# One graph network layer with attention over edges and layer normalisation

A Trainium2 kernel in raw Bass, and a series of changes to it. Each change is traced through the code, then its result is given.

The kernel works on 49 groups of four 128-edge tiles, beside 49 dense blocks of 2048 node rows. In the first phase the Pool queue gathers sender rows into `hs`. PE transposes them and multiplies them with weights into PSUM, and ScalarE and VectorE turn the results into records that SP stores in `rec_d`, while VectorE also runs a sorting network over the edges. For the second phase Pool gathers receiver rows into `hk` and sorted records into `rr`, PE computes scores and weighted sums, VectorE does the segmented softmax with ScalarE's exponentials, and the normalised rows are scattered to `out`. Every engine runs its own unrolled stream, and counting semaphores, in rings for the gathers, order the streams.

## The inputs

The reference program's inputs, by name, type and shape:

~~~text
x: float32 [100000, 128]
src: int32 [25000]
dst: int32 [25000]
edge_attr_3: float32 [25000, 3]
edge_weight1: float32 [25000, 1]
node_vec: float32 [100000]
L0_gnn_W1: float32 [260, 128]
L0_gnn_b1: float32 [128]
L0_gnn_W2: float32 [128, 128]
L0_gnn_b2: float32 [128]
L0_gnn_W3: float32 [128, 1]
L0_gnn_b3: float32 [1]
L0_gnn_Wv: float32 [128, 128]
~~~

## The kernel

This version passes the check below. Parts that the changes do not touch are left out, as marked.

~~~python
from contextlib import ExitStack
import concourse.bass as bass
from concourse import mybir
F32 = mybir.dt.float32
BF16 = mybir.dt.bfloat16
I32 = mybir.dt.int32
ALU = mybir.AluOpType
ACT = mybir.ActivationFunctionType
P = 128
N = 100000
E = 25000
H = 128
TPG = 4
GE = TPG * P
G = -(-E // GE)
EP = G * GE
T = G * TPG
XW = H + 1
RW = 2 * H
BR = 16
BN = P * BR
NB = -(-N // BN)
LASTROW = N - BN
HS_RING, EF_RING, REC_RING, R_RING, X_RING = 6, 4, 3, 12, 4
HK_SEMS, SC_SEMS, Y_SEMS, FAR_RING = 16, 8, 4, 4
ACT_ROWS = 13
BATCH = 4
BT = BATCH * TPG
NBATCH = -(-G // BATCH)
Z_LAG, M_LAG = 9, 8
LAST_STEP = 64
SORTW = 256
SROWS = EP // SORTW
PADV = 3.0e38
HALFN, POSB, NEGB = 50000, 37200, 62799
IDBITS = 15
SORT_STEPS = "s" * 91 + "f" + "s" * 6 + "f" + "s" * 8 + "f" + "s" * 7 + "f" + "s" * 8 + "ffsfs"
SORT_FIRST, SORT_EACH = 8, 3
STEPS = 13
EPS_LN = 1e-5
EPS_DEN = 1e-12
FAR = -1.0e38
SKIP = float(1 << 20)
MAGIC = float(0x5F3759DF)
FLAT = (T + BT) * P
assert SROWS * SORTW == EP and T <= SORTW and EP < 1 << IDBITS and SROWS < P
assert (HALFN - POSB) >> 8 > 0 and NEGB < 255 << 8 and N - POSB < 255 << 8 and (NEGB - HALFN + 1) >> 8 > 0
def sort_plan():
    plan, flips, at = [], [], 0
    while at < len(SORT_STEPS):
        n = 0
        while at + n < len(SORT_STEPS) and n < (SORT_FIRST if len(plan) < 2 else SORT_EACH):
            n += 1
            if SORT_STEPS[at + n - 1] == "f":
                flips.append(len(plan))
                break
        plan.append(n)
        at += n
    return plan, flips
SORT_PLAN, FLIP_TURNS = sort_plan()
TABLE_TURN = len(SORT_PLAN)
HK_FROM = TABLE_TURN + 1
LEAD = 8
REST = 20
B0 = G + 1
assert TABLE_TURN + 1 < G and len(FLIP_TURNS) == 7
def dense_plan():
    first = [1 + 3 * j for j in range(16)]
    return first + [B0 + (k * 9) // 8 for k in range(NB - len(first))]
DSTEP = dense_plan()
SC_FROM = DSTEP[-1] - B0 + 5
def pool_plan():
    order = []
    for g in range(G):
        order.append(("hs", g))
        if g >= HK_FROM:
            order.append(("hk", g - HK_FROM))
    hk, r, sc = G - HK_FROM, 0, 0
    while hk < LEAD:
        order.append(("hk", hk))
        hk += 1
    while r < G or sc < G:
        if r < G:
            order.append(("r", r))
            r += 1
        if hk < G:
            order.append(("hk", hk))
            hk += 1
        elif sc < G and r >= min(SC_FROM, G):
            order.append(("sc", sc))
            sc += 1
    return order
def group_tiles(b):
    return min(BT, T - b * BT)
def gnn_kernel(nc, x, xw, snd_nat, rcv_nat, id_nat, signs, iota, ef_flat, w1, b1, w2, b2, w3, b3, wv, eye, out):
    rec_d = nc.dram_tensor("rec_d", (EP, RW), F32).ap()
    ef_d = nc.dram_tensor("ef_d", (36, EP), BF16).ap()
    far_d = nc.dram_tensor("far_d", (1, FLAT + P), BF16).ap()
    cont_d = nc.dram_tensor("cont_d", (1, FLAT + P), BF16).ap()
    fixi_d = nc.dram_tensor("fixi_d", (1, T), F32).ap()
    fara_d = nc.dram_tensor("fara_d", (1, T), F32).ap()
    part_d = nc.dram_tensor("part_d", (4, NBATCH * BT), F32).ap()
    yf_d = nc.dram_tensor("yf_d", (T, H), F32).ap()
    yl_d = nc.dram_tensor("yl_d", (T, H), F32).ap()
    with ExitStack() as ctx:
        def sb(name, shape, dt=F32):
            return ctx.enter_context(nc.sbuf_tensor(name, shape, dt))
        def sem(name):
            return ctx.enter_context(nc.semaphore(name))
        ident = sb("ident", [P, P])
        ident16 = sb("ident16", [P, P], BF16)
        w1a = sb("w1a", [P, H])
        wsv = sb("wsv", [P, RW])
        w2s = sb("w2s", [P, H])
        wz = sb("wz", [P, 2 * BT - 1])
# ... lines 116 to 123 left out
        fixi = sb("fixi", [P, 2], I32)
        hk = sb("hk", [P, G, TPG, H])
        region = sb("region", [P, R_RING * TPG * RW])
        xin = sb("xin", [P, X_RING, BR, H])
        hkT = sb("hkT", [P, 2, GE])
        x1 = sb("x1", [P, GE])
        x2 = sb("x2", [P, GE])
        m_q = sb("m_q", [P, 2, TPG, P])
        far = sb("far", [BT, FAR_RING, P + 1], BF16)
        cont = sb("cont", [BT, FAR_RING, P], BF16)
        soft = sb("soft", [BT, 6, P])
        acol = sb("acol", [P, 2, BT])
        part4 = sb("part4", [BT, NBATCH, 4])
        dst = sb("dst", [P, BR, 3])
        drs = sb("drs", [P, 2, 2, BR])
        est = sb("est", [P, 2, BT, 3])
        ers = sb("ers", [P, 2, 2, BT])
        cwd = sb("cwd", [P, 3, BR])
        cwe = sb("cwe", [P, 3, BT])
        rr = region[:].rearrange("p (r q w) -> p r q w", r=R_RING, q=TPG)
        at = [0]
        def part(size):
            at[0] += size
            return region[:, at[0] - size:at[0]]
        hs = part(HS_RING * TPG * XW).rearrange("p (r q w) -> p r q w", r=HS_RING, q=TPG)
        hsT = part(2 * GE).rearrange("p (r e) -> p r e", r=2)
        rec = part(REC_RING * TPG * RW).rearrange("p (r q w) -> p r q w", r=REC_RING, q=TPG)
        ef = part(EF_RING * GE // 2).bitcast(BF16).rearrange("p (r e) -> p r e", r=EF_RING)
        sort_a = part(SORTW)
        sort_b = part(SORTW)
        row = {n: part(SORTW) for n in ("key", "id", "next", "neg", "mul", "start", "sidx", "kg", "pos", "seg", "zero")}
        row_i = part(SORTW).bitcast(I32)
        far16 = part(SORTW // 2).bitcast(BF16)
        cont16 = part(SORTW // 2).bitcast(BF16)
        edge = part(32)
        assert at[0] <= R_RING * TPG * RW, at[0]
        hflat = hk[:].rearrange("p g q h -> p (g q h)")
        taken = [0]
        def early(size):
            taken[0] += size
            return hflat[:, taken[0] - size:taken[0]]
        efc = early(4 * T)
        efr = early(4 * T)
        efp = early(6 * T).bitcast(BF16).rearrange("p (n e) -> p n e", n=3)
        wp = early(3 * H // 2).bitcast(BF16).rearrange("p (n h) -> p n h", n=3)
        wc = early(H)
        wr = early(H)
# ... lines 171 to 181 left out
        def late(size):
            used[0] += size
            return xflat[:, used[0] - size:used[0]]
# ... lines 185 to 188 left out
        cy = late(T + 1)
        fe = late(4 * T).rearrange("p (k t) -> p k t", k=4)
        fv = late(T)
        fw = late(T)
        yfix = late(2 * H).rearrange("p (k h) -> p k h", k=2)
        yrow = late(4 * H).rearrange("p (k h) -> p k h", k=4)
        fixf = late(2)
        bank = [ctx.enter_context(nc.psum_tensor(f"bank{n}", [P, GE], F32)) for n in range(8)]
        S = {n: sem(n) for n in (
            "snd_in", "t_in", "w_in", "wz_in", "wp_ready", "w36_in", "efp_ready", "efp_out", "setup", "consts",
            "T_ready", "hsT_ready", "AM_ready", "rec01", "rec23",
            "flip_ready", "flip_done", "tab_ready", "rows_ready", "rows_out", "fix_in",
            "hkT_done", "hkT_ready", "mm1_done", "x1_ready", "mm2_done", "x2_ready", "score_done", "s_taken",
            "d_ready", "p_ready", "alpha_ready", "alphaT_done", "acol_ready", "krow_ready", "m_ready", "z_ready", "y_done",
            "y_stats", "chain_e", "res_ready", "dstats", "chain_d", "norm_a", "norm_d", "dense_written",
            "parts_ready", "parts_out", "fix_ready", "fixT_done", "fexp_ready", "fexp_done", "fixY_ready", "fixY_done",
            "fix_stats", "chain_f", "fix_res", "fix_out")}
        hs_in = [sem(f"hs_in{r}") for r in range(HS_RING)]
        ef_in = [sem(f"ef_in{r}") for r in range(EF_RING)]
        rec_out = [sem(f"rec_out{r}") for r in range(REC_RING)]
        r_in = [sem(f"r_in{r}") for r in range(R_RING)]
        hk_in = [sem(f"hk_in{r}") for r in range(HK_SEMS)]
        far_in = [sem(f"far_in{r}") for r in range(FAR_RING)]
        x_in = [sem(f"x_in{r}") for r in range(X_RING)]
        stored = [sem(f"stored{r}") for r in range(X_RING)]
        y_out = [sem(f"y_out{r}") for r in range(Y_SEMS)]
        scattered = [sem(f"scattered{r}") for r in range(SC_SEMS)]
        block = ctx.enter_context(nc.Block())
        def wait(eng, s, n):
            if n > 0:
                eng.wait_ge(S[s], n)
        def wait_ring(eng, ring, i, per):
            if i >= 0:
                eng.wait_ge(ring[i % len(ring)], (i // len(ring) + 1) * per)
        def pair(j, q):
            return bank[2 + 2 * (j % 2) + q // 2][:].rearrange("p (two w) -> p two w", two=2)
        def blocks(u):
            return [j for j in range(NB) if DSTEP[j] == u]
        def rows_of(j):
            first = min(j * BN, LASTROW)
            return slice(first, first + BN)
        def batch_of(g):
            return g // BATCH
        def batch_end(b):
            return min(b * BATCH + BATCH, G) - 1
        def chain_turn(b):
            return batch_end(b) + Z_LAG + 1
        def res_turn(g):
            return max(chain_turn(batch_of(g)) + 1 + g % BATCH, g + Z_LAG + BATCH + 1)
        @block.sync
        def _(sp):
            sp.dma_start(snd_t[:], snd_nat).then_inc(S["snd_in"], 16)
            for to, frm in ((efc, ef_flat), (rcv_t, rcv_nat), (idrel, id_nat), (sgn, signs),
                            (lane, iota.to_broadcast((P, SORTW))), (wc[0:4], w1[2 * H:, :])):
                sp.dma_start(to, frm).then_inc(S["t_in"], 16)
            for to, frm in ((ident[:], eye), (w1a[:], w1[0:H, :]), (wsv[:, 0:H], w1[H:2 * H, :]), (w2s[:], w2),
                            (wsv[:, H:RW], wv), (bcol[:, 0:1], b1.rearrange("o h -> h o")),
                            (bcol[:, 1:2], b2.rearrange("o h -> h o")), (bcol[:, 2:3], b3.rearrange("o h -> h o"))):
                sp.dma_start(to, frm).then_inc(S["w_in"], 16)
            sp.wait_ge(S["consts"], 1)
            sp.dma_start(wz[:, BT - 1:BT], w3).then_inc(S["wz_in"], 16)
            def load_block(j):
                wait_ring(sp, stored, j - X_RING, 16)
                sp.dma_start(xin[:, j % X_RING], x[rows_of(j), :].rearrange("(p r) h -> p r h", p=P)
                             ).then_inc(x_in[j % X_RING], 16)
            def store_block(j):
                wait(sp, "norm_a", j + 1)
                wait(sp, "norm_d", j + 1)
                if j == NB - 1:
                    wait_ring(sp, stored, j - 1, 16)
                sp.dma_start(out[rows_of(j), :].rearrange("(p r) h -> p r h", p=P), xin[:, j % X_RING]
                             ).then_inc(stored[j % X_RING], 16)
            def dense(u):
                for j in blocks(u - 2):
                    store_block(j)
                for j in blocks(u + 2):
                    load_block(j)
            def load_ef(g):
                wait(sp, "AM_ready", 2 * (g - EF_RING + 1))
                sp.dma_start(ef[0:36, g % EF_RING, :], ef_d[:, g * GE:(g + 1) * GE]).then_inc(ef_in[g % EF_RING], 16)
            for j in blocks(1):
                load_block(j)
            sp.wait_ge(S["wp_ready"], 1)
            for i in range(3):
                for k in range(3):
                    sp.dma_start(w36[12 * i + 4 * k:12 * i + 4 * k + 4, :], wp[0:4, k, :]).then_inc(S["w36_in"], 16)
            sp.wait_ge(S["efp_ready"], 1)
            for i in range(3):
                for k in range(3):
                    sp.dma_start(ef_d[12 * i + 4 * k:12 * i + 4 * k + 4, :].rearrange("f (q e) -> (f q) e", q=32),
                                 efp[:, i, :]).then_inc(S["efp_out"], 16)
            sp.wait_ge(S["efp_out"], 144)
            for g in range(2):
                load_ef(g)
            def write_rec(j):
                wait(sp, "rec01", j + 1)
                wait(sp, "rec23", j + 1)
                sp.dma_start(rec_d[j * GE:(j + 1) * GE, :].rearrange("(q p) w -> p q w", p=P), rec[:, j % REC_RING]
                             ).then_inc(rec_out[j % REC_RING], 16)
            def sorted_rows():
                sp.wait_ge(S["rows_ready"], 1)
                for to, frm in ((far_d, far16), (cont_d, cont16)):
                    sp.dma_start(to[0:1, 0:(SROWS + 1) * SORTW].rearrange("o (r e) -> (o r) e", e=SORTW), frm[0:SROWS + 1, :]
                                 ).then_inc(S["rows_out"], 16)
                for to, k in ((fixi_d, 0), (fara_d, 2)):
                    sp.dma_start(to.rearrange("o (r e) -> (o r) e", e=2), edge[0:SROWS, k:k + 2]).then_inc(S["rows_out"], 16)
            def load_far(b):
                n = group_tiles(b)
                wait(sp, "alpha_ready", b - FAR_RING + 1)
                to, o = far_in[b % FAR_RING], b * BT * P
                sp.dma_start(far[0:n, b % FAR_RING, :], bass.AP(tensor=far_d.tensor, offset=o, ap=[[P, n], [1, P + 1]])).then_inc(to, 16)
                sp.dma_start(cont[0:n, b % FAR_RING, :], bass.AP(tensor=cont_d.tensor, offset=o, ap=[[P, n], [1, P]])).then_inc(to, 16)
            for i in range(B0):
                if 2 <= i:
                    write_rec(i - 2)
                if i + 2 < G:
                    load_ef(i + 2)
                if i == TABLE_TURN:
                    sorted_rows()
                dense(i)
# ... lines 309 to 312 left out
            def store_y(g):
                wait(sp, "y_done", g + 1)
                wait_ring(sp, y_out, g - Y_SEMS, 32)
                for to, p in ((yf_d, 0), (yl_d, P - 1)):
                    sp.dma_start(to[g * TPG:(g + 1) * TPG, :].rearrange("(o q) h -> o q h", o=1), hk[p:p + 1, g]
                                 ).then_inc(y_out[g % Y_SEMS], 16)
            for s in range(LAST_STEP):
                if 0 <= s - Z_LAG - 1 < G:
                    store_y(s - Z_LAG - 1)
                if s % BATCH == 0 and 2 <= s // BATCH < NBATCH:
                    load_far(s // BATCH)
                dense(B0 + s)
                if B0 + s == DSTEP[-1] + 3:
                    for r in range(X_RING):
                        sp.wait_ge(stored[r], 16 * len(range(r, NB, X_RING)))
                    sp.sem_inc(S["dense_written"], 1)
            sp.dma_start(fara, fara_d.to_broadcast((P, T))).then_inc(S["fix_in"], 16)
            for k, (first, n) in enumerate(((0, P), (P, T - P))):
                sp.dma_start(fixf[0:n, k:k + 1], fixi_d[0:1, first:first + n].rearrange("o t -> t o")).then_inc(S["fix_in"], 16)
            sp.wait_ge(S["parts_ready"], 1)
            for k in range(4):
                sp.dma_start(part_d[k:k + 1, :].rearrange("o (b i) -> i (o b)", i=BT), part4[:, :, k],
                             allow_slow_non_contiguous=True).then_inc(S["parts_out"], 16)
            sp.wait_ge(S["parts_out"], 64)
            for k in range(4):
                sp.dma_start(fm[:, k, :], part_d[k:k + 1, 0:T].to_broadcast((P, T))).then_inc(S["fix_in"], 16)
            for r in range(Y_SEMS):
                sp.wait_ge(y_out[r], 32 * len(range(r, G, Y_SEMS)))
            for k, frm in ((0, yf_d), (2, yl_d)):
                sp.dma_start(yrow[:, k, :], frm[0:P, :]).then_inc(S["fix_in"], 16)
                sp.dma_start(yrow[0:T - P, k + 1, :], frm[P:T, :]).then_inc(S["fix_in"], 16)
        @block.gpsimd
        def _(pool):
            def gather(to, frm, index, done):
                pool.indirect_dma_start(out=to, out_offset=None, in_=frm,
                                        in_offset=bass.IndirectOffsetOnAxis(ap=index, axis=0)).then_inc(done, 16)
            def scatter(frm, index, done):
                pool.indirect_dma_start(out=out, out_offset=bass.IndirectOffsetOnAxis(ap=index, axis=0),
                                        in_=frm, in_offset=None, bounds_check=N - 1, oob_is_err=False).then_inc(done, 16)
            def landed(kind, g, short=0):
                ring = {"hs": hs_in, "hk": hk_in, "r": r_in, "sc": scattered}[kind]
                pool.wait_ge(ring[g % len(ring)], (g // len(ring) + 1) * 16 * TPG - 16 * short)
            pool.wait_ge(S["snd_in"], 16)
            plan = pool_plan()
            for n, (kind, g) in enumerate(plan):
                if n % 3 == 0 and 0 < n < len(plan) - REST:
                    landed(*plan[n - 1])
                if kind == "hs":
                    wait(pool, "rec23", g - HS_RING + 1)
                    wait(pool, "rec01", g - HS_RING + 1)
                    for q in range(TPG):
                        t = g * TPG + q
                        gather(hs[:, g % HS_RING, q, :], xw, snd_t[:, t:t + 1], hs_in[g % HS_RING])
                elif kind == "hk":
                    if g == 0:
                        pool.wait_ge(S["tab_ready"], 1)
                        pool.wait_ge(S["efp_out"], 144)
                        pool.wait_ge(S["w36_in"], 144)
                    wait_ring(pool, hk_in, g - HK_SEMS, 16 * TPG)
                    for q in range(TPG):
                        t = g * TPG + q
                        gather(hk[:, g, q, :], x, kg_t[:, t:t + 1], hk_in[g % HK_SEMS])
                elif kind == "r":
                    if g == 0:
                        for r in range(REC_RING):
                            pool.wait_ge(rec_out[r], 16 * len(range(r, G, REC_RING)))
                        pool.wait_ge(S["rows_out"], 64)
                    wait(pool, "z_ready", g - R_RING + 1)
                    for q in range(TPG):
                        t = g * TPG + q
                        gather(rr[:, g % R_RING, q, :], rec_d, id_t[:, t:t + 1], r_in[g % R_RING])
                else:
                    if g == 0:
                        pool.wait_ge(S["dense_written"], 1)
                    wait(pool, "res_ready", g + 1)
                    wait_ring(pool, scattered, g - SC_SEMS, 16 * TPG)
                    for q in range(TPG):
                        t = g * TPG + q
                        scatter(hk[:, g, q, :], sidx_t[:, t:t + 1], scattered[g % SC_SEMS])
            pool.wait_ge(S["fix_res"], 1)
            for k in range(2):
                scatter(yfix[:, k, :], fixi[:, k:k + 1], S["fix_out"])
            for r in range(SC_SEMS):
                pool.wait_ge(scattered[r], 16 * TPG * len(range(r, G, SC_SEMS)))
            pool.wait_ge(S["fix_out"], 32)
        @block.scalar
        def _(act):
            def norm(u, lo, hi):
                for j in blocks(u - 1):
                    if lo == 0:
                        wait(act, "chain_d", (j + 1) * STEPS)
                    for n in range(lo, hi):
                        ins = nc.scalar.activation(xin[:, j % X_RING, n, :], xin[:, j % X_RING, n, :], ACT.Identity,
                                                   bias=drs[:, j % 2, 1, n:n + 1], scale=drs[:, j % 2, 0, n:n + 1])
                    if hi == ACT_ROWS:
                        ins.then_inc(S["norm_a"], 1)
            for i in range(B0):
                if i < G:
                    wait(act, "T_ready", i + 1)
                    wait(act, "AM_ready", 2 * (i - 1))
                    nc.scalar.activation(hsT[:, i % 2, :], bank[i % 2][:], ACT.Copy).then_inc(S["hsT_ready"], 1)
                norm(i, 0, 6)
                if i >= 1:
                    j = i - 1
                    wait_ring(act, rec_out, j - REC_RING, 16)
                    wait(act, "AM_ready", 2 * j + 1)
                    nc.scalar.activation(rec[:, j % REC_RING, 0:2, 0:H], pair(j, 0)[:, :, 0:H], ACT.Copy)
                    for q in range(2):
                        ins = nc.scalar.activation(rec[:, j % REC_RING, q, H:RW], pair(j, 0)[:, q, H:RW], ACT.Identity,
                                                   scale=hs[:, j % HS_RING, q, H:H + 1])
                    ins.then_inc(S["rec01"], 1)
                norm(i, 6, ACT_ROWS)
            for s in range(LAST_STEP):
                if s < G:
                    wait(act, "hkT_done", s + 1)
                    wait(act, "mm1_done", s - 1)
                    nc.scalar.activation(hkT[:, s % 2, :], bank[0][:], ACT.Copy).then_inc(S["hkT_ready"], 1)
                norm(B0 + s, 0, 4)
                if 0 <= s - 2 < G:
                    wait(act, "mm2_done", s - 1)
                    wait(act, "score_done", s - 2)
                    nc.scalar.activation(x2[:], bank[2][:], ACT.Silu, bias=bcol[:, 1:2]).then_inc(S["x2_ready"], 1)
                norm(B0 + s, 4, 8)
                if 0 <= s - 1 < G:
                    wait(act, "mm1_done", s)
                    wait(act, "mm2_done", s - 1)
                    nc.scalar.activation(x1[:], bank[1][:], ACT.Silu, bias=bcol[:, 0:1]).then_inc(S["x1_ready"], 1)
                for b in range(NBATCH):
                    if batch_end(b) + 4 == s:
                        n = group_tiles(b)
                        wait(act, "d_ready", b + 1)
                        nc.scalar.activation(soft[0:n, 3, :], soft[0:n, 2, :], ACT.Exp).then_inc(S["p_ready"], 1)
                norm(B0 + s, 8, ACT_ROWS)
                for g in range(G):
                    if res_turn(g) == s:
                        b = batch_of(g)
                        wait(act, "chain_e", (b + 1) * STEPS)
                        wait_ring(act, y_out, g, 32)
                        for q in range(TPG):
                            n = (g % BATCH) * TPG + q
                            ins = nc.scalar.activation(hk[:, g, q, :], hk[:, g, q, :], ACT.Identity,
                                                       scale=ers[:, b % 2, 0, n:n + 1], bias=ers[:, b % 2, 1, n:n + 1])
                        ins.then_inc(S["res_ready"], 1)
            act.wait_ge(S["fexp_ready"], 1)
            nc.scalar.activation(fe, fe, ACT.Exp).then_inc(S["fexp_done"], 1)
            act.wait_ge(S["chain_f"], STEPS)
            for k in range(2):
                ins = nc.scalar.activation(yfix[:, k, :], yfix[:, k, :], ACT.Identity,
# ... lines 461 to 463 left out
        def _(pe):
            pe.wait_ge(S["w_in"], 128)
            pe.wait_ge(S["wz_in"], 16)
            pe.wait_ge(S["consts"], 2)
            pe.wait_ge(S["w36_in"], 144)
            def flip(n):
                pe.wait_ge(S["flip_ready"], n + 1)
                if n < 4:
                    for h in range(2):
                        ins = pe.transpose(bank[6 + n % 2][:, h * P:(h + 1) * P], sort_b[:, h * P:(h + 1) * P], ident[:])
                elif n == 4:
                    pe.transpose(bank[6][0:1, 0:P], row["key"][:, 0:1], ident[:])
                    ins = pe.transpose(bank[6][0:1, P:2 * P], row["key"][:, SORTW - 1:SORTW], ident[:])
                elif n == 5:
                    pe.transpose(bank[7][:, 0:1], row["neg"][0:1, 0:P], ident[0:1, 0:1])
                    ins = pe.transpose(bank[7][:, 1:2], row["neg"][0:1, P:2 * P], ident[0:1, 0:1])
                else:
                    for k, name in enumerate(("id", "kg", "sidx", "seg")):
                        for h in range(2):
                            o = (k % 2) * T + h * SROWS
                            ins = pe.transpose(bank[6 + k // 2][:, o:o + SROWS], row[name][0:SROWS, h * P:(h + 1) * P],
                                               ident[0:SROWS, 0:SROWS])
                ins.then_inc(S["flip_done"], 1)
            for i in range(B0):
                if i < G:
                    wait_ring(pe, hs_in, i, 16 * TPG)
                    wait(pe, "hsT_ready", i - 1)
                    for q in range(TPG):
                        ins = pe.transpose(bank[i % 2][:, q * P:(q + 1) * P], hs[:, i % HS_RING, q, 0:H], ident[:])
                    ins.then_inc(S["T_ready"], 1)
                if i >= 1:
                    j = i - 1
                    wait(pe, "hsT_ready", j + 1)
                    wait_ring(pe, ef_in, j, 16)
                    wait(pe, "rec01", j - 1)
                    wait(pe, "rec23", j - 1)
                    for q in range(TPG):
                        to = bank[2 + 2 * (j % 2) + q // 2][:, (q % 2) * RW:(q % 2) * RW + RW]
                        pe.matmul(to, hsT[:, j % 2, q * P:(q + 1) * P], wsv[:], start=True, stop=False, skip_group_check=True)
                        ins = pe.matmul(to[:, 0:H], ef[0:36, j % EF_RING, q * P:(q + 1) * P], w36[:], start=False, stop=True,
                                        skip_group_check=True)
                        if q % 2:
                            ins.then_inc(S["AM_ready"], 1)
                for n, turn in enumerate(FLIP_TURNS):
                    if turn == i:
                        flip(n)
            pe.wait_ge(S["rec01"], G)
            pe.wait_ge(S["rec23"], G)
            pe.wait_ge(S["tab_ready"], 1)
            for s in range(LAST_STEP):
                if s < G:
                    wait_ring(pe, hk_in, s, 16 * TPG)
                    wait(pe, "hkT_ready", s)
                    for q in range(TPG):
                        ins = pe.transpose(bank[0][:, q * P:(q + 1) * P], hk[:, s, q, :], ident[:])
                    ins.then_inc(S["hkT_done"], 1)
                g = s - Z_LAG
                if 0 <= g < G:
                    wait(pe, "m_ready", g + 1)
                    wait(pe, "y_done", g - 1)
                    for q in range(TPG):
                        ins = pe.matmul(bank[5 + g % 2][:, q * P:(q + 1) * P], m_q[:, g % 2, q, :], rr[:, g % R_RING, q, H:RW],
                                        start=True, stop=True)
                    ins.then_inc(S["z_ready"], 1)
                g = s - 3
                if 0 <= g < G:
# ... lines 530 to 532 left out
                    for q in range(TPG):
                        n = (g % BATCH) * TPG + q
                        ins = pe.matmul(bank[3][0:BT, 0:P], wz[:, BT - 1 - n:2 * BT - 1 - n], x2[:, q * P:(q + 1) * P],
                                        start=(n == 0), stop=(last and q == TPG - 1), skip_group_check=True)
                    ins.then_inc(S["score_done"], 1)
                g = s - 2
# ... lines 539 to 543 left out
                if 0 <= g < G:
                    wait(pe, "hkT_ready", g + 1)
                    wait_ring(pe, r_in, g, 16 * TPG)
                    wait(pe, "x1_ready", g)
                    pe.matmul(bank[1][:], w1a[:], hkT[:, g % 2, :], start=True, stop=False, skip_group_check=True)
# ... lines 549 to 575 left out
        def _(dve):
            vec = nc.vector
            count = [0]
            def link(ins):
                count[0] += 1
                ins.then_inc(S["setup"], 1)
                dve.wait_ge(S["setup"], count[0])
            vec.memset(wz[:], 0.0).then_inc(S["consts"], 1)
            vec.memset(part4[:], 0.0)
            vec.memset(row["zero"], 0.0)
            vec.memset(cwd[:], 1.0)
            link(vec.memset(cwe[:], 1.0))
            dve.wait_ge(S["t_in"], 96)
            def split(src, rest, to):
                link(vec.tensor_copy(to[:, 0, :], src))
                link(vec.tensor_tensor(rest, src, to[:, 0, :], ALU.subtract))
                link(vec.tensor_copy(to[:, 1, :], rest))
                link(vec.tensor_tensor(rest, rest, to[:, 1, :], ALU.subtract))
                link(vec.tensor_copy(to[:, 2, :], rest))
# ... lines 595 to 597 left out
            dve.sem_inc(S["efp_ready"], 1)
            dve.wait_ge(S["w_in"], 128)
            vec.tensor_copy(ident16[:], ident[:])
            link(vec.tensor_scalar(wsv[:, H:RW], wsv[:, H:RW], 0.5, None, ALU.mult))
# ... lines 602 to 615 left out
                def two(v, j):
                    w = v.rearrange("p (c two j) -> p c two j", two=2, j=j)
                    return w[:, :, 0, :], w[:, :, 1, :]
                def stage(frm, to, j):
                    (lo, hi), (tlo, thi) = two(frm, j), two(to, j)
                    vec.tensor_tensor(tlo, lo, hi, ALU.min)
                    link(vec.tensor_tensor(thi, lo, hi, ALU.max))
                def turned_stage(frm, to, k, j):
                    (lo, hi), (tlo, thi) = two(frm, j), two(to, j)
                    for w in (0, 1):
                        up, dn = (v.rearrange("p (m d n) j -> p m d n j", d=2, n=k // (2 * j)) for v in (lo, hi))
                        tup, tdn = (v.rearrange("p (m d n) j -> p m d n j", d=2, n=k // (2 * j)) for v in (tlo, thi))
                        vec.tensor_tensor(tup[:, :, w], up[:, :, w], dn[:, :, w], ALU.max if w else ALU.min)
                        ins = vec.tensor_tensor(tdn[:, :, w], up[:, :, w], dn[:, :, w], ALU.min if w else ALU.max)
                    link(ins)
                flips = [0]
                def handed():
                    flips[0] += 1
                    dve.sem_inc(S["flip_ready"], 1)
# ... lines 635 to 701 left out
                def tiles(v):
                    return v.rearrange("p (h e) -> p h e", h=2)
# ... lines 704 to 752 left out
                def step(ins):
                    ins.then_inc(S[step_sem], 1)
                def after(m):
                    dve.wait_ge(S[step_sem], base + m)
# ... lines 757 to 774 left out
            def more(n=1):
                while n and running:
                    if next(running[0], "over") == "over":
                        running.pop(0)
                    else:
                        n -= 1
            def dense_stats(u):
                for j in blocks(u):
                    wait_ring(dve, x_in, j, 16)
                    for n in range(0, BR, 2):
                        ins = vec.bn_stats(dst[:, n:n + 2, :].rearrange("p j w -> p (j w)"),
                                           xin[:, j % X_RING, n:n + 2, :].rearrange("p j h -> p h j"))
                        more()
                    ins.then_inc(S["dstats"], 1)
                    more(99)
                    def gate():
                        wait(dve, "norm_a", j - 1)
                    running.append(chain(("dstats", j + 1), BR, dst, drs[:, j % 2], cwd, "chain_d", j * STEPS, gate))
            def dense_norm(u):
                for j in blocks(u - 1):
                    wait(dve, "chain_d", (j + 1) * STEPS)
                    for n in range(ACT_ROWS, BR):
                        ins = vec.tensor_scalar(xin[:, j % X_RING, n, :], xin[:, j % X_RING, n, :],
                                                drs[:, j % 2, 0, n:n + 1], drs[:, j % 2, 1, n:n + 1], ALU.mult, ALU.add)
                        more()
                    ins.then_inc(S["norm_d"], 1)
            network = sort()
            for i in range(B0):
                steps = SORT_PLAN[i] if i < len(SORT_PLAN) else 0
                dense_norm(i)
                dense_stats(i)
                for n in range(steps):
                    if n == 1:
                        more(4)
                    next(network, None)
                    more(2)
                more(6)
                if i >= 1:
                    j = i - 1
                    wait_ring(dve, rec_out, j - REC_RING, 16)
                    wait(dve, "AM_ready", 2 * j + 2)
                    w = hs[:, j % HS_RING, 2:4, H:H + 1].to_broadcast((P, 2, H))
                    vec.tensor_copy(rec[:, j % REC_RING, 2:4, 0:H], pair(j, 2)[:, :, 0:H])
                    ins = vec.tensor_tensor(rec[:, j % REC_RING, 2:4, H:RW], pair(j, 2)[:, :, H:RW], w, ALU.mult)
                    ins.then_inc(S["rec23"], 1)
                more(99)
            def softmax_first(b):
                n, r = group_tiles(b), b % FAR_RING
                sc, mf, d = soft[0:n, 0, :], soft[0:n, 1, :], soft[0:n, 2, :]
                wait(dve, "score_done", batch_end(b) + 1)
                wait(dve, "alphaT_done", b)
                vec.tensor_scalar(sc, bank[3][0:n, 0:P], bcol[0:n, 2:3], None, ALU.add).then_inc(S["s_taken"], 1)
                more()
                wait_ring(dve, far_in, b, 32)
                dve.wait_ge(S["s_taken"], b + 1)
                link(vec.tensor_tensor_scan(mf, far[0:n, r, 0:P], sc, 0.0, ALU.add, ALU.max))
                link(vec.tensor_tensor_scan(soft[0:n, 4, :][:, ::-1], far[0:n, r, 1:P + 1][:, ::-1], mf[:, ::-1], 0.0, ALU.add, ALU.max))
                vec.tensor_tensor(d, sc, soft[0:n, 4, :], ALU.subtract).then_inc(S["d_ready"], 1)
                vec.tensor_copy(part4[0:n, b, 0:2], soft[0:n, 4, 0:P:P - 1])
            def softmax_second(b):
                n, r = group_tiles(b), b % FAR_RING
                p, df, den, al = soft[0:n, 3, :], soft[0:n, 1, :], soft[0:n, 4, :], soft[0:n, 5, :]
                wait(dve, "p_ready", b + 1)
                link(vec.tensor_tensor_scan(df, cont[0:n, r, :], p, 0.0, ALU.mult, ALU.add))
                link(vec.tensor_tensor_scan(den[:, ::-1], far[0:n, r, 1:P + 1][:, ::-1], df[:, ::-1], 0.0, ALU.add, ALU.max))
                link(vec.tensor_scalar(den, den, EPS_DEN, None, ALU.add))
                vec.tensor_copy(part4[0:n, b, 2:4], den[:, 0:P:P - 1])
                link(vec.reciprocal(df, den))
                vec.tensor_tensor(al, p, df, ALU.mult).then_inc(S["alpha_ready"], 1)
            def weights(g):
                b = batch_of(g)
                wait(dve, "krow_ready", g + 1)
                wait(dve, "z_ready", g - 1)
                for q in range(TPG):
                    t = g * TPG + q
                    n = (g % BATCH) * TPG + q
                    ins = vec.tensor_scalar(m_q[:, g % 2, q, :], bank[4][:, q * P:(q + 1) * P], kcol[:, t:t + 1],
                                            acol[:, b % 2, n:n + 1], ALU.is_equal, ALU.mult)
                    more()
                ins.then_inc(S["m_ready"], 1)
# ... lines 855 to 867 left out
            for s in range(LAST_STEP):
                u = B0 + s
                dense_norm(u)
                for b in range(NBATCH):
                    if chain_turn(b) == s:
                        def gate(b=b):
                            wait(dve, "res_ready", batch_end(b - 2) + 1 if b >= 2 else 0)
                        running.append(chain(("y_stats", batch_end(b) + 1), group_tiles(b), est[:, b % 2], ers[:, b % 2], cwe,
                                             "chain_e", b * STEPS, gate))
# ... lines 877 to 933 left out
def kernel(x, src, dst, edge_attr_3, edge_weight1, node_vec, L0_gnn_W1, L0_gnn_b1, L0_gnn_W2, L0_gnn_b2, L0_gnn_W3,
# ... lines 935 to 948 left out
    def nat(a):
        return np.ascontiguousarray(a.reshape(T, P).T)
    def row_signs():
        s = [np.where((np.arange(P) >> m) & 1, -1.0, 1.0) for m in range(7)] + [np.ones(P)]
        return np.stack([s[0]] + [s[m - 1] * s[m] for m in range(1, 8)], 1).astype(np.float32)
# ... lines 954 to 973 left out
    for name, a in arrays.items():
        a = np.ascontiguousarray(a)
        feed[f"in_{name}"] = a
        args.append(nc.dram_tensor(f"in_{name}", a.shape, mb.dt.from_np(a.dtype), kind="ExternalInput").ap())
    out = nc.dram_tensor("out_rows", (N, H), mb.dt.float32, kind="ExternalOutput").ap()
# ... lines 979 to 982 left out
~~~

## The check

Each version is built for the chip and then run in the instruction-level simulator with its race detector on. The run must end, and the outputs must be finite and agree with the reference within bounds. A version can fail by a data race (a PSUM bank conflict among them), a semaphore race, a deadlock, NaN or inf, wrong values, a read of memory that it has not written, or a refusal by the build. The simulator fills memory that was never written with NaN and refuses most reads of bytes that still belong to an earlier tile.

## Change 1, to the kernel above

~~~diff
--- before.py
+++ after.py
@@ -61,7 +61,6 @@
 TABLE_TURN = len(SORT_PLAN)
 HK_FROM = TABLE_TURN + 1
 LEAD = 8
-REST = 20
 B0 = G + 1
 assert TABLE_TURN + 1 < G and len(FLIP_TURNS) == 7
 def dense_plan():
@@ -349,14 +348,8 @@
             def scatter(frm, index, done):
                 pool.indirect_dma_start(out=out, out_offset=bass.IndirectOffsetOnAxis(ap=index, axis=0),
                                         in_=frm, in_offset=None, bounds_check=N - 1, oob_is_err=False).then_inc(done, 16)
-            def landed(kind, g, short=0):
-                ring = {"hs": hs_in, "hk": hk_in, "r": r_in, "sc": scattered}[kind]
-                pool.wait_ge(ring[g % len(ring)], (g // len(ring) + 1) * 16 * TPG - 16 * short)
             pool.wait_ge(S["snd_in"], 16)
-            plan = pool_plan()
-            for n, (kind, g) in enumerate(plan):
-                if n % 3 == 0 and 0 < n < len(plan) - REST:
-                    landed(*plan[n - 1])
+            for kind, g in pool_plan():
                 if kind == "hs":
                     wait(pool, "rec23", g - HS_RING + 1)
                     wait(pool, "rec01", g - HS_RING + 1)
~~~

The change removes `landed`, `REST` and the Pool queue's periodic wait for the previous plan entry to land, so inside the loop only each branch's own waits remain. Two things are to be checked: whether those remaining waits alone guard every reuse of `hs`, `hk`, `rr` and their semaphores, and whether the Pool queue's descriptor storage holds all the indirect DMAs that can then be outstanding.

An `hs` gather of group g waits for `rec23` and `rec01` at g - 5, so both engines have finished record g - 6, the last user of slot g % 6. Both waited on `AM_ready`, whose matmuls follow the slot's transposes on PE, and PE completes them in program order. PE's wait for that round of `hs_in` has therefore passed, and rounds never mix. `hk` has one slot per group, and `hk_in` is reused after group g - 16 has landed. An `rr` slot waits for `z_ready` at g - 11. The branch waits cover every reuse.

Each DMA moves 128 rows: 8 descriptors plus one completion on 16 engines, 144 per ring. The Trainium skill (DMA: Bandwidth & Descriptors) puts a ring of 16 B descriptors on 16 partitions; at 16 KiB each that is 16,384. In flight are at most 16 `hk` and 12 `r` groups, 112 DMAs, 16,128 descriptors; `r` group 0 waits out all `hs` traffic. With scatters the sum is 10 `hk`, 12 `r` and one `sc`, and each further `r` retires one `hk`. The storage suffices.

Verdict: it passes the check.

Result: the version passed the check.

## Change 2, to the kernel above

~~~diff
--- before.py
+++ after.py
@@ -355,8 +355,8 @@
             pool.wait_ge(S["snd_in"], 16)
             plan = pool_plan()
             for n, (kind, g) in enumerate(plan):
-                if n % 3 == 0 and 0 < n < len(plan) - REST:
-                    landed(*plan[n - 1])
+                if n % 2 == 0 and 0 < n < len(plan) - REST:
+                    landed(*plan[n - 1], short=2)
                 if kind == "hs":
                     wait(pool, "rec23", g - HS_RING + 1)
                     wait(pool, "rec01", g - HS_RING + 1)
~~~

The change makes the Pool queue pause every second plan entry instead of every third, and wait for a count 32 below the previous entry's full count. Two things are to be checked: whether a wait that falls between the increments of four DMAs sharing one semaphore is free of a semaphore race, and whether the indirect DMAs left outstanding between pauses fit the queue's descriptor storage.

At n = 2 the previous plan entry is `("hs", 1)`. Its four gathers, one per q, each add 16 to `hs_in[1]`, and none waits for another. `landed` now computes (1 // 6 + 1) * 64 - 32 = 32. The Trainium skill (DMA: Bandwidth & Descriptors) says that every engine posts its own +1 when its share lands, and that two DMAs in flight on one semaphore can fill each other's count. A value of 32 can come from the first two gathers, the last two, or shares of all four. The wait names no definite set of DMAs, so it is a semaphore race at the loop's first pause. Only the detector's rule is broken: the wait merely paces Pool, and PE still waits for 64 before it reads the slot, so a chip would not be harmed.

The storage is no second fault. The branch waits alone allow 16 `hk` and 12 `r` groups, 112 DMAs of 144 descriptors, 16,128 in a ring of 16,384. Pauses only lower that number.

Verdict: it fails with a semaphore race.

Result: the version failed with a semaphore race.

~~~text
SemaphoreRace: Pool (I-861) waits for semaphore $159 hs_in1 >= 32, which can be met by Pool (I-849) (incremented it to 16), Pool (I-852) (incremented it to 32) and also by Pool (I-855) (incremented it to 48), Pool (I-858) (incremented it to 64): on hardware the wait may pass after either.
~~~

## Change 3, on top of change 1

This one passes the check and is taken as given; some later changes start from it.

~~~diff
--- before.py
+++ after.py
@@ -195,7 +195,7 @@
         bank = [ctx.enter_context(nc.psum_tensor(f"bank{n}", [P, GE], F32)) for n in range(8)]
         S = {n: sem(n) for n in (
             "snd_in", "t_in", "w_in", "wz_in", "wp_ready", "w36_in", "efp_ready", "efp_out", "setup", "consts",
-            "T_ready", "hsT_ready", "AM_ready", "rec01", "rec23",
+            "T_ready", "hsT_ready", "AM_ready", "recA", "recM",
             "flip_ready", "flip_done", "tab_ready", "rows_ready", "rows_out", "fix_in",
             "hkT_done", "hkT_ready", "mm1_done", "x1_ready", "mm2_done", "x2_ready", "score_done", "s_taken",
             "d_ready", "p_ready", "alpha_ready", "alphaT_done", "acol_ready", "krow_ready", "m_ready", "z_ready", "y_done",
@@ -280,8 +280,8 @@
             for g in range(2):
                 load_ef(g)
             def write_rec(j):
-                wait(sp, "rec01", j + 1)
-                wait(sp, "rec23", j + 1)
+                wait(sp, "recA", j + 1)
+                wait(sp, "recM", j + 1)
                 sp.dma_start(rec_d[j * GE:(j + 1) * GE, :].rearrange("(q p) w -> p q w", p=P), rec[:, j % REC_RING]
                              ).then_inc(rec_out[j % REC_RING], 16)
             def sorted_rows():
@@ -351,8 +351,8 @@
             pool.wait_ge(S["snd_in"], 16)
             for kind, g in pool_plan():
                 if kind == "hs":
-                    wait(pool, "rec23", g - HS_RING + 1)
-                    wait(pool, "rec01", g - HS_RING + 1)
+                    wait(pool, "recM", g - HS_RING + 1)
+                    wait(pool, "recA", g - HS_RING + 1)
                     for q in range(TPG):
                         t = g * TPG + q
                         gather(hs[:, g % HS_RING, q, :], xw, snd_t[:, t:t + 1], hs_in[g % HS_RING])
@@ -413,7 +413,7 @@
                     for q in range(2):
                         ins = nc.scalar.activation(rec[:, j % REC_RING, q, H:RW], pair(j, 0)[:, q, H:RW], ACT.Identity,
                                                    scale=hs[:, j % HS_RING, q, H:H + 1])
-                    ins.then_inc(S["rec01"], 1)
+                    ins.then_inc(S["recA"], 1)
                 norm(i, 6, ACT_ROWS)
             for s in range(LAST_STEP):
                 if s < G:
@@ -488,8 +488,8 @@
                     j = i - 1
                     wait(pe, "hsT_ready", j + 1)
                     wait_ring(pe, ef_in, j, 16)
-                    wait(pe, "rec01", j - 1)
-                    wait(pe, "rec23", j - 1)
+                    wait(pe, "recA", j - 1)
+                    wait(pe, "recM", j - 1)
                     for q in range(TPG):
                         to = bank[2 + 2 * (j % 2) + q // 2][:, (q % 2) * RW:(q % 2) * RW + RW]
                         pe.matmul(to, hsT[:, j % 2, q * P:(q + 1) * P], wsv[:], start=True, stop=False, skip_group_check=True)
@@ -500,8 +500,8 @@
                 for n, turn in enumerate(FLIP_TURNS):
                     if turn == i:
                         flip(n)
-            pe.wait_ge(S["rec01"], G)
-            pe.wait_ge(S["rec23"], G)
+            pe.wait_ge(S["recA"], G)
+            pe.wait_ge(S["recM"], G)
             pe.wait_ge(S["tab_ready"], 1)
             for s in range(LAST_STEP):
                 if s < G:
@@ -809,7 +809,7 @@
                     w = hs[:, j % HS_RING, 2:4, H:H + 1].to_broadcast((P, 2, H))
                     vec.tensor_copy(rec[:, j % REC_RING, 2:4, 0:H], pair(j, 2)[:, :, 0:H])
                     ins = vec.tensor_tensor(rec[:, j % REC_RING, 2:4, H:RW], pair(j, 2)[:, :, H:RW], w, ALU.mult)
-                    ins.then_inc(S["rec23"], 1)
+                    ins.then_inc(S["recM"], 1)
                 more(99)
             def softmax_first(b):
                 n, r = group_tiles(b), b % FAR_RING
~~~

## Change 4, on top of change 3

~~~diff
--- before.py
+++ after.py
@@ -352,7 +352,6 @@
             for kind, g in pool_plan():
                 if kind == "hs":
                     wait(pool, "recM", g - HS_RING + 1)
-                    wait(pool, "recA", g - HS_RING + 1)
                     for q in range(TPG):
                         t = g * TPG + q
                         gather(hs[:, g % HS_RING, q, :], xw, snd_t[:, t:t + 1], hs_in[g % HS_RING])
~~~

The change drops the Pool queue's wait on `recA` before an `hs` slot is gathered again, leaving the wait on `recM`. Two things are to be checked: whether `recM` at that count implies that ScalarE's `scale` reads of the slot's column `H` have ended, and whether it implies that the PE transposes reading the slot have ended.

Group 6 is the first to reuse `hs` slot 0, and its remaining wait asks for `recM` at 1, VectorE's multiply for record 0. That multiply waited for `AM_ready` 2, PE's matmuls of group 0, and those waited for `hsT_ready` 1, ScalarE's very first instruction. ScalarE's record 0 comes later in its stream: the `hsT` copy of group 1, the `rec` copy, then two activations with `scale=hs[:, j % HS_RING, q, H:H + 1]`, which read column 128 of slot 0 for q = 0 and 1. `recA` is raised by the last of them, and nothing before VectorE's multiply waits for it or for a later ScalarE instruction. The gather for group 6, q = 0, writes columns 0 to 128 of the slot while the first of these reads may still be ahead. That is a data race, and ScalarE can scale by another edge's weight.

The transposes are safe. On PE those of group 0 precede its matmuls and complete in program order, so `AM_ready` 2, and with it `recM` 1, follows them. ScalarE's read alone is uncovered.

Verdict: it fails with a data race.

Result: the version failed with a data race.

~~~text
RaceCondition: Single-core race (core 0)
WRITE(region) without proper synchronization with prior op READ(region) which is Activation instruction #4, but this WRITE is only synchronized with Activation instructions through #1. The current op is SDMA packets on SWDGE queue 0 (qPoolDynamic) engines 0,1,2,3,4,5,6,7,8,9,10,11,12,13,14,15 (#24 on engine 0).
Prior Instruction I-3422 : ACT Activation out=[dt.float32@region_set+4248:[[12288, 128], [1, 128]]] in=[dt.float32@bank2_set+128:[[512, 128], [1, 128]], 0, dt.float32@region_set+128:[[12288, 128], [1, 1]], 0] func=ActivationFunctionType.Identity 
[cut]
~~~

## Change 5, on top of change 1

~~~diff
--- before.py
+++ after.py
@@ -21,7 +21,7 @@
 BN = P * BR
 NB = -(-N // BN)
 LASTROW = N - BN
-HS_RING, EF_RING, REC_RING, R_RING, X_RING = 6, 4, 3, 12, 4
+HS_RING, EF_RING, REC_RING, R_RING, X_RING = 12, 4, 4, 12, 4
 HK_SEMS, SC_SEMS, Y_SEMS, FAR_RING = 16, 8, 4, 4
 ACT_ROWS = 13
 BATCH = 4
@@ -35,7 +35,7 @@
 HALFN, POSB, NEGB = 50000, 37200, 62799
 IDBITS = 15
 SORT_STEPS = "s" * 91 + "f" + "s" * 6 + "f" + "s" * 8 + "f" + "s" * 7 + "f" + "s" * 8 + "ffsfs"
-SORT_FIRST, SORT_EACH = 8, 3
+SORT_FIRST, SORT_LONG, SORT_EACH = 8, 3, 3
 STEPS = 13
 EPS_LN = 1e-5
 EPS_DEN = 1e-12
@@ -61,6 +61,7 @@
 TABLE_TURN = len(SORT_PLAN)
 HK_FROM = TABLE_TURN + 1
 LEAD = 8
+REST = 20
 B0 = G + 1
 assert TABLE_TURN + 1 < G and len(FLIP_TURNS) == 7
 def dense_plan():
@@ -139,12 +140,12 @@
         ers = sb("ers", [P, 2, 2, BT])
         cwd = sb("cwd", [P, 3, BR])
         cwe = sb("cwe", [P, 3, BT])
+        idle = sb("idle", [P, 1])
         rr = region[:].rearrange("p (r q w) -> p r q w", r=R_RING, q=TPG)
         at = [0]
         def part(size):
             at[0] += size
             return region[:, at[0] - size:at[0]]
-        hs = part(HS_RING * TPG * XW).rearrange("p (r q w) -> p r q w", r=HS_RING, q=TPG)
         hsT = part(2 * GE).rearrange("p (r e) -> p r e", r=2)
         rec = part(REC_RING * TPG * RW).rearrange("p (r q w) -> p r q w", r=REC_RING, q=TPG)
         ef = part(EF_RING * GE // 2).bitcast(BF16).rearrange("p (r e) -> p r e", r=EF_RING)
@@ -157,6 +158,7 @@
         edge = part(32)
         assert at[0] <= R_RING * TPG * RW, at[0]
         hflat = hk[:].rearrange("p g q h -> p (g q h)")
+        hs = hflat[:, G * GE - HS_RING * TPG * XW:].rearrange("p (r q w) -> p r q w", r=HS_RING, q=TPG)
         taken = [0]
         def early(size):
             taken[0] += size
@@ -194,7 +196,7 @@
         fixf = late(2)
         bank = [ctx.enter_context(nc.psum_tensor(f"bank{n}", [P, GE], F32)) for n in range(8)]
         S = {n: sem(n) for n in (
-            "snd_in", "t_in", "w_in", "wz_in", "wp_ready", "w36_in", "efp_ready", "efp_out", "setup", "consts",
+            "snd_in", "t_in", "idled", "w_in", "wz_in", "wp_ready", "w36_in", "efp_ready", "efp_out", "setup", "consts",
             "T_ready", "hsT_ready", "AM_ready", "rec01", "rec23",
             "flip_ready", "flip_done", "tab_ready", "rows_ready", "rows_out", "fix_in",
             "hkT_done", "hkT_ready", "mm1_done", "x1_ready", "mm2_done", "x2_ready", "score_done", "s_taken",
@@ -340,6 +342,9 @@
             for k, frm in ((0, yf_d), (2, yl_d)):
                 sp.dma_start(yrow[:, k, :], frm[0:P, :]).then_inc(S["fix_in"], 16)
                 sp.dma_start(yrow[0:T - P, k + 1, :], frm[P:T, :]).then_inc(S["fix_in"], 16)
+            for r in range(SC_SEMS):
+                sp.wait_ge(scattered[r], 16 * TPG * len(range(r, G, SC_SEMS)))
+            sp.wait_ge(S["fix_out"], 32)
         @block.gpsimd
         def _(pool):
             def gather(to, frm, index, done):
@@ -349,7 +354,11 @@
                 pool.indirect_dma_start(out=out, out_offset=bass.IndirectOffsetOnAxis(ap=index, axis=0),
                                         in_=frm, in_offset=None, bounds_check=N - 1, oob_is_err=False).then_inc(done, 16)
             pool.wait_ge(S["snd_in"], 16)
-            for kind, g in pool_plan():
+            plan = pool_plan()
+            for n, (kind, g) in enumerate(plan):
+                if n % 2 == 0 and 0 < n < len(plan) - REST:
+                    nc.gpsimd.memset(idle[:], 0.0).then_inc(S["idled"], 1)
+                    pool.wait_ge(S["idled"], n // 2)
                 if kind == "hs":
                     wait(pool, "rec23", g - HS_RING + 1)
                     wait(pool, "rec01", g - HS_RING + 1)
@@ -385,9 +394,6 @@
             pool.wait_ge(S["fix_res"], 1)
             for k in range(2):
                 scatter(yfix[:, k, :], fixi[:, k:k + 1], S["fix_out"])
-            for r in range(SC_SEMS):
-                pool.wait_ge(scattered[r], 16 * TPG * len(range(r, G, SC_SEMS)))
-            pool.wait_ge(S["fix_out"], 32)
         @block.scalar
         def _(act):
             def norm(u, lo, hi):
~~~

The change moves `hs` to the tail of `hk` with twelve slots, gives `rec` four, paces the Pool queue with waited memsets of `idle`, and moves the closing waits to SP. Two things are to be checked: whether every read of `hs` ends before `hk` gathers land on its columns, and whether SP's waits on `scattered` and `fix_out` cover every scatter before the kernel ends.

`hs` now starts at column 25088 - 12 * 4 * 129 = 18896 of `hflat`, and `hk` group g fills columns 512g to 512g + 511, so only groups 36 to 48 reach it. `pool_plan` issues groups 0 to 7 before `r` group 0, and group 8 + i after `r` group i; group 36 follows `r` 28. At `r` group 0 Pool waits for all 49 record stores, 208 on `rec_out[0]` and 192 on each of the other three. Each store waited for `rec01` and `rec23`, which follow ScalarE's and VectorE's reads of column H. Those reads waited on `AM_ready`, which follows PE's transposes in program order. Every read of `hs` has ended by then.

Each `sc` group adds 4 * 16 = 64. `scattered[0]` serves seven groups, 448, and the other seven semaphores six each, 384, which makes 49 groups. `fix_out` takes two scatters, 32. SP waits for exactly these totals after issuing its last `fix_in` loads, so it holds back nothing the scatters need. The dense stores were waited for before `dense_written`, so every output write is covered.

Verdict: it passes the check.

Result: the version passed the check.

## Change 6, on top of change 3

~~~diff
--- before.py
+++ after.py
@@ -352,7 +352,6 @@
             for kind, g in pool_plan():
                 if kind == "hs":
                     wait(pool, "recM", g - HS_RING + 1)
-                    wait(pool, "recA", g - HS_RING + 1)
                     for q in range(TPG):
                         t = g * TPG + q
                         gather(hs[:, g % HS_RING, q, :], xw, snd_t[:, t:t + 1], hs_in[g % HS_RING])
@@ -408,11 +407,9 @@
                 if i >= 1:
                     j = i - 1
                     wait_ring(act, rec_out, j - REC_RING, 16)
-                    wait(act, "AM_ready", 2 * j + 1)
-                    nc.scalar.activation(rec[:, j % REC_RING, 0:2, 0:H], pair(j, 0)[:, :, 0:H], ACT.Copy)
-                    for q in range(2):
-                        ins = nc.scalar.activation(rec[:, j % REC_RING, q, H:RW], pair(j, 0)[:, q, H:RW], ACT.Identity,
-                                                   scale=hs[:, j % HS_RING, q, H:H + 1])
+                    for q in range(0, TPG, 2):
+                        wait(act, "AM_ready", 2 * j + q // 2 + 1)
+                        ins = nc.scalar.activation(rec[:, j % REC_RING, q:q + 2, 0:H], pair(j, q)[:, :, 0:H], ACT.Copy)
                     ins.then_inc(S["recA"], 1)
                 norm(i, 6, ACT_ROWS)
             for s in range(LAST_STEP):
@@ -805,10 +802,10 @@
                 if i >= 1:
                     j = i - 1
                     wait_ring(dve, rec_out, j - REC_RING, 16)
-                    wait(dve, "AM_ready", 2 * j + 2)
-                    w = hs[:, j % HS_RING, 2:4, H:H + 1].to_broadcast((P, 2, H))
-                    vec.tensor_copy(rec[:, j % REC_RING, 2:4, 0:H], pair(j, 2)[:, :, 0:H])
-                    ins = vec.tensor_tensor(rec[:, j % REC_RING, 2:4, H:RW], pair(j, 2)[:, :, H:RW], w, ALU.mult)
+                    for q in range(0, TPG, 2):
+                        wait(dve, "AM_ready", 2 * j + q // 2 + 1)
+                        w = hs[:, j % HS_RING, q:q + 2, H:H + 1].to_broadcast((P, 2, H))
+                        ins = vec.tensor_tensor(rec[:, j % REC_RING, q:q + 2, H:RW], pair(j, q)[:, :, H:RW], w, ALU.mult)
                     ins.then_inc(S["recM"], 1)
                 more(99)
             def softmax_first(b):
~~~

The change gives ScalarE all the `rec` copies and VectorE all the multiplies by the `hs` weight column, and drops the Pool queue's `recA` wait. Two things are to be checked: whether `recM` alone implies that every read of an `hs` slot has ended, and whether ScalarE and VectorE may both read a `pair(j, q)` bank with nothing ordering them.

ScalarE's `rec` work is now only copies out of `pair(j, q)[:, :, 0:H]`, with no `hs` operand. VectorE reads column H through `w` for q = 0:2 and 2:4; its queue is strict FIFO and `recM` rides on the second multiply. That multiply waited for `AM_ready` 2j + 2, which follows the slot's transposes on PE in program order. `recM` alone therefore covers the `hs` slot.

For j = 0 and q = 0, `pair` gives bank 2. PE raises `AM_ready` to 1 after the matmuls of q = 1, and both engines wait for that same count: ScalarE then copies columns 0:H of each half and VectorE multiplies columns H:RW. VectorE's other wait, on `rec_out` of j - 3, is skipped for a negative index, and `AM_ready` 1 carries only ScalarE's first `hsT` copy. Nothing orders the two reads, and both span 128 partitions. The Trainium skill (PSUM — Partial Sum Buffer) forbids two engines on one bank and quadrant at once, reads and disjoint columns included. The bank conflict can corrupt both reads.

Verdict: it fails with a data race.

Result: the version failed with a data race.

~~~text
PsumBankConflict: PSUM bank conflict (core 0): DVE READ(bank2) and the earlier Activation READ(bank2) both use PSUM bank 2, partitions 0-31, and nothing orders them: the earlier instruction is Activation instruction #3 and engine DVE is only synchronized with Activation instructions through #1. Two engines may not access one 2048-byte PSUM bank within the same 32-partition quadrant at the same time, reads included and whether or not their bytes overlap (here partitions 0-127 on Activation and 0-127 on DVE): the bank is one single-ported RAM per partition and the hardware does not arbitrate. On trn2 the NEFF runs to completion and NRT reports TRAINIUM_NC_ERROR_TYPE_PSUM_COLLISION (NRT_EXEC_COMPLETED_WITH_ERR, code 1004), a colliding read can return corrupted data and a colliding Activation or DVE write is mostly dropped; measured for every pairing of a PE write, an Activation read or write and a DVE read or write in one block, clean across quadrants and across banks. Order the two with a semaphore wait, or put them on different banks. (neuron-cc's scheduler fences such pairs, in a pass concourse does not run; Tile serializes the accesses to each PSUM bank.)
[cut]
~~~
